# A change to a kernel

A Trainium2 kernel in raw Bass. Each change is traced through the code before it is run; then its result is given, and at the end why.

## The inputs

From the reference program:

~~~python
kernel_name = 'mk_lm_tower_d1_tok_ids512_r4_60e75c'
~~~

The reference program's inputs, by name, type and shape:

~~~text
x: int32 [32, 128]
L0_tok_token_emb: float32 [128, 128]
L0_tok_time_lin_w: float32 [64]
L0_tok_time_lin_b: float32 [64]
L0_tok_time_w: float32 [64]
L0_tok_time_b: float32 [64]
L0_tok_vel_w1: float32 [64]
L0_tok_vel_b1: float32 [64]
L0_tok_vel_w2: float32 [128, 64]
L0_tok_vel_b2: float32 [128]
L0_tok_vel_ln_g: float32 [128]
L0_tok_vel_ln_b: float32 [128]
L0_tok_dur_lin_w: float32 [64]
L0_tok_dur_lin_b: float32 [64]
L0_tok_dur_w: float32 [64]
L0_tok_dur_b: float32 [64]
L0_attn_W_qkv: float32 [128, 384]
L0_attn_b_qkv: float32 [384]
L0_attn_W_proj: float32 [128, 128]
L0_attn_b_proj: float32 [128]
L0_ffn_Ws: float32 [128, 8]
L0_ffn_bs: float32 [8]
L0_ffn_W1: float32 [8, 128, 512]
L0_ffn_b1: float32 [8, 512]
L0_ffn_W2: float32 [8, 512, 128]
L0_ffn_b2: float32 [8, 128]
~~~

## The kernel

This version passes the check below. Parts that the changes do not touch are left out, as marked.

~~~python
from contextlib import ExitStack
import concourse.bass as bass
import numpy as np
from concourse import mybir
ALU = mybir.AluOpType
ACT = mybir.ActivationFunctionType
AX = mybir.AxisListType
F32 = mybir.dt.float32
I32 = mybir.dt.int32
U32 = mybir.dt.uint32
BF16 = mybir.dt.bfloat16
F16 = mybir.dt.float16
P = 128
D = 128
H = 8
DH = D // H
HALF = D // 2
E = 8
F = 512
FC = F // P
TOKENS = 32 * 128
CAT, TIME0, NOTE0, VEL0, DUR0, VOCAB = 128, 128, 378, 410, 418, 668
TIME_STEPS = DUR_STEPS = 250
VEL_BINS = 32
ROWS = VOCAB + 1
TILES = -(-ROWS // P)
LAST = ROWS - (TILES - 1) * P
PAIRS = TILES // 2
NOTES_AND_VEL = VEL0 // P
VEL_AT = VEL0 % P
N_VEL = DUR0 - VEL0
EPS = 1e-5
SCALE = DH ** -0.5
BLOCKS = (ROWS - E) // P + E
HEAD_MM = 4
TAIL_MM = 4
BACK_DMA = BLOCKS - TAIL_MM
WIDE = 2 * D + 1
BIAS_ROWS = 65
JOBS = TOKENS // P
MM_JOBS = 17
DMA_JOBS = JOBS - MM_JOBS
MM_TOKENS = MM_JOBS * P
DMA_TOKENS = DMA_JOBS * P
TWO_PI_BELOW = 6.283185
ROUND = 1.5 * 2.0 ** 23
PHASE_ROWS = 7
DATA_ROWS = 4
def vocabulary_rows():
    v = np.arange(TILES * P)
    rows = np.zeros((PHASE_ROWS, TILES * P), np.float32)
    time = (v >= TIME0) & (v < NOTE0)
    note = (v >= NOTE0) & (v < VEL0)
    dur = (v >= DUR0) & (v < VOCAB)
    rows[0, time] = (v[time] - TIME0).astype(np.float32) / np.float32(TIME_STEPS)
    rows[1, time] = 1.0
    rows[2, dur] = (v[dur] - DUR0).astype(np.float32) / np.float32(DUR_STEPS)
    rows[3, dur] = 1.0
    rows[4, note] = (v[note] - NOTE0) // 12
    rows[5, note] = (v[note] - NOTE0) % 12
    rows[6, note] = 1.0
    return rows[:, P:]
def pitch_rows():
    i = np.arange(D // 4)
    rows = np.zeros((PHASE_ROWS - DATA_ROWS, D), np.float32)
    rows[0, 0::4] = rows[0, 1::4] = 2.0 ** -i / (2 * np.pi)
    rows[1, 2::4] = rows[1, 3::4] = (i + 1) / 12
    rows[2, 1::2] = 1 / 4
    return rows
def build(nc, x_dma, x_mm, phases, vel, vel_scale, consts, token_emb, weights, rows, w1, w2, b2, out):
    rows_by_expert = nc.dram_tensor("rows_by_expert", [ROWS + P - 1, WIDE], F32)
    row_slots = nc.dram_tensor("row_slots", [P * TILES, 1], U32)
    y_blocks = nc.dram_tensor("y_blocks", [BLOCKS * P, D], F32)
    y_early = nc.dram_tensor("y_early", [BACK_DMA * P + 1, D], F32)
    LOAD_ORDER = (4, 5, 6, 0, 1, 7, 2, 8, 3, 9, 10, 11, 12)
    SINE_TILES = ((1, 2, HALF), (2, 4, 0), (4, 6, HALF))
    WARM_0, WARM_A, WARM_B, WARM_C, WARM_D, WARM_E, WARM_F, WARM_G = 4, 0, 2, 1, 6, 8, 1, 4
    PAIR_ORDER = (0, 2, 1)
    with ExitStack() as ctx:
        def sb(name, shape, dt=F32):
            return ctx.enter_context(nc.sbuf_tensor(name, shape, dt))
        def sem(name):
            return ctx.enter_context(nc.semaphore(name))
# ... lines 84 to 114 left out
        block_no = sb("block_no", [1, BLOCKS])
        row_no = sb("row_no", [P, BLOCKS])
        slot_no = sb("slot_no", [P, HEAD_MM * P])
        h = sb("h", [P, TILES, D])
# ... lines 119 to 154 left out
        slot = sb("slot", [P, TILES, 1])
        slot_int = sb("slot_int", [P, TILES, 1], U32)
        slot_back = sb("slot_back", [P, TILES, 1], U32)
        head_pick = sb("head_pick", [P, TILES, HEAD_MM * P])
        diag = sb("diag", [P, TILES, P], F16)
        slot_row = sb("slot_row", [P, ROWS], F16)
        tail_pick = head_pick.rearrange("p t n -> p (t n)")[:, 0:TAIL_MM * ROWS].rearrange("p (i n) -> p i n", n=ROWS)
        ended = sb("ended", [1, BLOCKS, E - 1])
        skipped = sb("skipped", [1, BLOCKS, E - 1])
        padding = sb("padding", [1, 1, E])
        sums = sb("sums", [1, 2, BLOCKS, 1])
        block_expert = sb("block_expert", [1, BLOCKS], I32)
        block_row = sb("block_row", [1, BLOCKS], I32)
        xb = sb("xb", [P, BLOCKS, WIDE])
        xT = sb("xT", [P, 2, P])
        w1_now = sb("w1_now", [P, 3, F + FC])
        act_hid = sb("act_hid", [P, 2, FC, P])
        y = sb("y", [P, BLOCKS, D])
        y_row = sb("y_row", [P, TILES, D])
        tab = sb("tab", [P, TILES, D])
        tab3 = sb("tab3", [P, TILES, 3, D], BF16)
        tok_row = sb("tok_row", [P, DMA_JOBS])
        tok_tile = sb("tok_tile", [P, DMA_JOBS])
        tok = sb("tok", [P, DMA_JOBS], U32)
        tok_slot = sb("tok_slot", [P, DMA_JOBS], U32)
        mm_tok = sb("mm_tok", [P, MM_TOKENS], F16)
        pick = sb("pick", [P, TILES, MM_TOKENS], BF16)
        spent = attention.rearrange("p i t d -> p (i t) d")
        got, made = spent[:, 0:DMA_JOBS], spent[:, DMA_JOBS:JOBS]
        scratch = sb("scratch", [1, 8])
        ps = ctx.enter_context(nc.psum_tensor("ps", [P, 8, 512], F32))
        ps_phase = [ps[:, g, :].rearrange("p (t n) -> p t n", t=2)[:, :, 0:D + HALF] for g in range(PAIRS)]
        ps_vel = ps[:, 4, 0:P]
        ps_zv = [ps[:, g, :].rearrange("p (t k n) -> p t k n", t=2, k=2) for g in range(PAIRS)]
        ps_o = [ps[:, g, 0:2 * P].rearrange("p (t n) -> p t n", n=P) for g in range(PAIRS)]
        ps_turn = [ps[:, PAIRS + g, 0:2 * P].rearrange("p (t n) -> p t n", n=P) for g in range(PAIRS)]
        ps_gate_wb = ps[:, 6, 256:256 + 2 * E].rearrange("p (k e) -> p k e", e=E)
        ps_gate = ps[:, 6, 0:TILES * E].rearrange("p (t e) -> p t e", e=E)
        ps_rank = ps[:, 6, 64:64 + 2 * (TILES + 1) * E].rearrange("p (k t e) -> p k t e", k=2, e=E)
        ps_idle = ps[:, 7, :]
        ps_xT = [ps[:, i, 0:P] for i in (0, 1)]
        ps_hid = [ps[:, i, :].rearrange("p (c n) -> p c n", n=P) for i in (2, 3)]
        ps_y = [ps[:, i, 0:P] for i in (4, 5)]
# ... lines 198 to 258 left out
        block_in = [sem(f"block_in{b}") for b in range(BLOCKS)]
        xT_ps = sem("xT_ps")
        xT_done = sem("xT_done")
        w1_staged = sem("w1_staged")
        up_done = sem("up_done")
        gelu_done = sem("gelu_done")
        down_done = sem("down_done")
        y_done = sem("y_done")
        y_read = sem("y_read")
        zero_row_out = sem("zero_row_out")
        early_out = sem("early_out")
        y_out = sem("y_out")
        experts_done = sem("experts_done")
        slots_out = sem("slots_out")
        tok_slots = sem("tok_slots")
        y_back = [sem(f"y_back{t}") for t in range(TILES)]
        tab_done = sem("tab_done")
        high_done = sem("high_done")
        rest_done = sem("rest_done")
        mid_done = sem("mid_done")
        low_done = sem("low_done")
        tok_done = sem("tok_done")
        pick_done = sem("pick_done")
        picked = sem("picked")
        made_done = sem("made_done")
        DMA_PARTS = ((0, 5), (5, 9), (9, DMA_JOBS - 2), (DMA_JOBS - 2, DMA_JOBS - 1), (DMA_JOBS - 1, DMA_JOBS))
        rows_got = [sem(f"rows_got{i}") for i in range(len(DMA_PARTS))]
        out_done = sem("out_done")
        MM_BANK = 4
        MM_BANKS = -(-MM_JOBS // MM_BANK)
        ctx.enter_context(nc.allow_low_precision("sums of small whole numbers are exact"))
        def last_rows(t):
            return P if t < TILES - 1 else LAST
        block = ctx.enter_context(nc.Block())
        @block.sync
        def _(sp):
            sp.dma_start(ph_in[:, :], phases[:, :]).then_inc(phases_in, 16)
            sp.dma_start(rw[:, :], rows[:, :]).then_inc(rw_in, 16)
            sp.dma_start(h[:, 0, :], token_emb[:, :]).then_inc(emb_in, 16)
            sp.dma_start(w[:, :], weights[:, :]).then_inc(w_in, 16)
            sp.dma_start(con[:, :, :], consts[:, :, :]).then_inc(con_in, 16)
            sp.dma_start(vel_gb[:, :, :], vel_scale[:, :, :]).then_inc(scale_in, 16)
            sp.dma_start(tok_in[:, :], x_dma[:, :]).then_inc(tok_loaded, 16)
            sp.dma_start(mm_in[:, :], x_mm.broadcast_to([P, MM_TOKENS])).then_inc(mm_loaded, 16)
            sp.dma_start(w1_sb[:, :, :], w1[:, :, :]).then_inc(w1_in, 16)
            sp.dma_start(w2_sb[:, :, :, :], w2[:, :, :, :]).then_inc(w2_in, 16)
            sp.dma_start(b2_sb[:, :, :], b2.broadcast_to([P, E, D])).then_inc(b2_in, 16)
            sp.wait_ge(zeros_set, 1)
            zero_rows = zeros.bitcast(F32)
            sp.dma_start(rows_by_expert.ap()[ROWS:, :], zero_rows[0:P - 1, :]).then_inc(slack_out, 16)
            sp.dma_start(y_early.ap()[BACK_DMA * P:, :], zero_rows[0:1, 0:D]).then_inc(zero_row_out, 16)
            sp.wait_ge(slot_done, 1)
            sp.dma_start(row_slots.rearrange("(p t) n -> p (t n)", p=P), slot_int[:, :, 0]).then_inc(slots_out, 16)
            sp.wait_ge(blocks_done, 1)
            sp.wait_ge(slack_out, 16)
            sp.wait_ge(rows_sorted, TILES * 16)
            for b in LOAD_ORDER:
                a = D if b < HEAD_MM else 0
                row = sp.value_load(block_row[0:1, b:b + 1], min_val=0, max_val=ROWS - 1)
                sp.dma_start(xb[:, b, a:], rows_by_expert.ap()[bass.ds(row, P), a:]).then_inc(block_in[b], 16)
            for b in range(BLOCKS):
                sp.wait_ge(y_done, b + 1)
                if b < BACK_DMA:
                    sp.dma_start(y_early.ap()[b * P:(b + 1) * P, :], y[:, b, :]).then_inc(early_out, 16)
                sp.dma_start(y_blocks.ap()[b * P:(b + 1) * P, :], y[:, b, :]).then_inc(y_out, 16)
            for c, (a, b) in enumerate(DMA_PARTS):
                sp.wait_ge(rows_got[c], (b - a) * 16)
                sp.dma_start(out[0:DMA_TOKENS, :].rearrange("(p j) n -> p j n", p=P)[:, a:b, :],
                             got[:, a:b, :]).then_inc(out_done, 16)
            sp.wait_ge(out_done, 16 * (len(DMA_PARTS) + MM_BANKS))
        @block.gpsimd
        def _(pool):
            seq = [0]
            def then(ins):
                seq[0] += 1
                ins.then_inc(pool_seq, 1)
                pool.wait_ge(pool_seq, seq[0])
            pool.memset(neg_half[:, :], -0.5)
            pool.memset(ones[:, :], 1.0)
            pool.memset(ones_bf[:, :], 1.0)
            pool.memset(nil[:, :], 0.0)
            pool.memset(onehot[:, TILES - 1, :], 0.0)
            pool.memset(less[:, TILES - 1, :], 0.0)
            pool.memset(block_start[:, 0, 0:1], 0.0)
            pool.iota(tie_rank[:, :], [[-1, E]], base=E, channel_multiplier=0, allow_small_or_imprecise_dtypes=True)
            pool.iota(expert_no[:, :], [[1, E]], base=0, channel_multiplier=0, allow_small_or_imprecise_dtypes=True)
            pool.iota(block_no[:, :], [[1, BLOCKS]], base=0, channel_multiplier=0,
                      allow_small_or_imprecise_dtypes=True)
            pool.iota(slot_no[:, :], [[1, HEAD_MM * P]], base=0, channel_multiplier=0,
                      allow_small_or_imprecise_dtypes=True)
            pool.iota(row_no[:, :], [[P, BLOCKS]], base=0, channel_multiplier=1,
                      allow_small_or_imprecise_dtypes=True).then_inc(consts_set, 1)
            pool.wait_ge(consts_set, 1)
            n_var = [0]
            def inverse_root(n, at, m, r):
                n_var[0] += 1
                pool.wait_ge(var_done, n_var[0])
                k = at.stop - at.start
                then(pool.tensor_scalar(ve[0:n, at, 0], m[0:n, at, 1], EPS, 0.0, ALU.add, ALU.add))
                pool.tensor_tensor(r[0:n, at, 0], ve[0:n, at, 0], neg_half[0:n, 0:k], ALU.pow).then_inc(rstd_done, 1)
            def residual(i, g):
                a = slice(2 * g, 2 * g + 2)
                pool.wait_ge(x1_done, i + 1)
                pool.tensor_tensor(hx[:, a, :], h[:, a, :], x1[:, a, :], ALU.add).then_inc(hx_done, 1)
            def pair_root(g, m, r):
                inverse_root(P, slice(2 * g, 2 * g + 2), m, r)
            pair_root(PAIR_ORDER[0], mv, rstd)
            pair_root(PAIR_ORDER[1], mv, rstd)
            inverse_root(HALF, slice(TILES, TILES + 1), mv, rstd)
            residual(0, PAIR_ORDER[0])
            pair_root(PAIR_ORDER[2], mv, rstd)
            residual(1, PAIR_ORDER[1])
# ... lines 371 to 374 left out
            for t in (2 * PAIR_ORDER[-1], 2 * PAIR_ORDER[-1] + 1):
                ins = pool.tensor_scalar(x2[:, t, :], h2[:, t, :], mv2[:, t, 0:1], rstd2[:, t, :],
                                         ALU.subtract, ALU.mult)
            ins.then_inc(x2_done, 1)
            pool.wait_ge(source_done, 1)
            pool.wait_ge(pmax_done, 1)
            pool.wait_ge(x2_done, PAIRS)
            for t in range(TILES):
                n = last_rows(t)
                pool.indirect_dma_start(
                    out=rows_by_expert.ap()[:, :], out_offset=bass.IndirectOffsetOnAxis(ap=source[0:n, t, :], axis=0),
                    in_=wide_rows[0:n, t, :], in_offset=None).then_inc(rows_sorted, 16)
            pool.wait_ge(tok_done, 1)
            pool.wait_ge(slots_out, 16)
            for j in range(DMA_JOBS):
                pool.indirect_dma_start(
                    out=tok_slot[:, j:j + 1], out_offset=None, in_=row_slots.ap()[:, :],
                    in_offset=bass.IndirectOffsetOnAxis(ap=tok[:, j:j + 1], axis=0)).then_inc(tok_slots, 16)
            pool.wait_ge(zero_row_out, 16)
            pool.wait_ge(early_out, BACK_DMA * 16)
            for t in range(TILES):
                n = last_rows(t)
                pool.indirect_dma_start(
                    out=y_row[0:n, t, :], out_offset=None, in_=y_early.ap()[:, :],
                    in_offset=bass.IndirectOffsetOnAxis(ap=slot_back[0:n, t, :], axis=0)).then_inc(y_back[t], 16)
            pool.wait_ge(tok_slots, DMA_JOBS * 16)
            pool.wait_ge(y_out, BLOCKS * 16)
            for c, (a, b) in enumerate(DMA_PARTS):
                for j in range(a, b):
                    pool.indirect_dma_start(
                        out=got[:, j, :], out_offset=None, in_=y_blocks.ap()[:, :],
                        in_offset=bass.IndirectOffsetOnAxis(ap=tok_slot[:, j:j + 1], axis=0)).then_inc(rows_got[c], 16)
        @block.scalar
        def _(act):
# ... lines 409 to 415 left out
            def sines(i):
                g = PAIR_ORDER[i]
                a, b, c = SINE_TILES[g]
                act.wait_ge(frac_done, i + 1)
                ins = act.activation(h[:, a:b, c:], frac[:, a:b, c:], ACT.Sin, scale=TWO_PI_BELOW)
                if c == HALF:
                    act.wait_ge(phases_done, i + 1)
                    ins = act.activation(h[:, a:b, 0:HALF], ps_phase[g][:, a - 2 * g:, D:], ACT.Copy)
                ins.then_inc(sines_done, 1)
            sines(0)
            act.wait_ge(bias_part, 1)
            act.activation(bias3[0:32, :], part[0:32, :], ACT.Copy)
            act.wait_ge(bias_rest, 1)
            act.activation(second[64:, :], rest[64:, :], ACT.Copy).then_inc(bias_second, 1)
            sines(1)
            act.activation(bias3[32:64, :], rest[32:64, :], ACT.Copy).then_inc(bias_done, 1)
            def x1T_copy(i, g):
                act.wait_ge(x1T_ps, i + 1)
                act.activation(x1T[:, 2 * g:2 * g + 2, :], ps_turn[g], ACT.Copy).then_inc(x1T_done, 1)
            def exps(i, g):
                act.wait_ge(zs_done, i + 1)
                act.activation(prob[:, 2 * g:2 * g + 2, :], zs[:, 2 * g:2 * g + 2, :], ACT.Exp,
                               scale=SCALE).then_inc(exp_done, 1)
            def attT_copy(i, g):
                act.wait_ge(attT_ps, i + 1)
                act.activation(attT[:, 2 * g:2 * g + 2, :], ps_turn[g], ACT.Copy).then_inc(attT_done, 1)
            def h2T_copy(i, g):
                act.wait_ge(h2T_ps, i + 1)
                act.activation(h2T[:, 2 * g:2 * g + 2, :], ps_turn[g], ACT.Copy).then_inc(h2T_done, 1)
            x1T_copy(0, PAIR_ORDER[0])
            sines(2)
# ... lines 447 to 452 left out
            def xT_copy(b):
                act.wait_ge(xT_ps, b + 1)
                if b >= 2:
                    act.wait_ge(up_done, b - 1)
                act.activation(xT[:, b % 2, :], ps_xT[b % 2], ACT.Copy).then_inc(xT_done, 1)
            def gelu(b):
                act.wait_ge(up_done, b + 1)
                if b >= 2:
                    act.wait_ge(down_done, b - 1)
                for c in range(FC):
                    act.activation(act_hid[:, b % 2, c, :], ps_hid[b % 2][:, c, :], ACT.Gelu,
                                   bias=w1_now[:, b % 3, F + c:F + c + 1]).then_inc(gelu_done, 1)
            act.activation(scratch[:, 3:4], zeros[0:1, 0:1], ACT.Gelu)
            xT_copy(0)
            for b in range(BLOCKS):
                if b + 1 < BLOCKS:
                    xT_copy(b + 1)
                gelu(b)
            def high(t):
                n = last_rows(t)
                act.wait_ge(tab_done, t + 1)
                act.activation(tab3[0:n, t, 0, :], tab[0:n, t, :], ACT.Copy).then_inc(high_done, 1)
            def mid(t):
                n = last_rows(t)
                act.wait_ge(rest_done, t + 1)
                act.activation(tab3[0:n, t, 1, :], tab[0:n, t, :], ACT.Copy).then_inc(mid_done, 1)
            high(0)
            for t in range(TILES):
                if t + 1 < TILES:
                    high(t + 1)
                mid(t)
            for c in range(MM_BANKS):
                a, b = c * MM_BANK, min(c * MM_BANK + MM_BANK, MM_JOBS)
                act.wait_ge(picked, c + 1)
                act.activation(made[:, a:b, :], ps[:, c, 0:(b - a) * D].rearrange("p (j n) -> p j n", n=D),
                               ACT.Copy).then_inc(made_done, 1)
                act.wait_ge(made_done, c + 1)
                act.dma_start(out[DMA_TOKENS:, :].rearrange("(p j) n -> p j n", p=P)[:, a:b, :],
                              made[:, a:b, :]).then_inc(out_done, 16)
        @block.tensor
        def _(pe):
            def keep_warm(n):
                for _ in range(n):
                    pe.matmul(ps_idle, zeros[:, 0:P], zeros[:, 0:F], start=True, stop=True)
            pe.wait_ge(zeros_set, 1)
            keep_warm(6)
            pe.wait_ge(phases_in, 16)
            pe.wait_ge(cols_scaled, 1)
            for g in PAIR_ORDER:
                a, b, c = SINE_TILES[g]
                for t in range(a, b):
                    mm = pe.matmul(ps_phase[g][:, t - 2 * g, c:], row_basis[:, (t - 1) * P:t * P], phase_cols[:, c:],
                                   start=True, stop=True)
                mm.then_inc(phases_done, 1)
            pe.wait_ge(vel_hidden, 1)
            pe.matmul(ps_vel, vel_hid, vel_w2, start=True, stop=True).then_inc(vel_out, 1)
            keep_warm(WARM_0)
            pe.wait_ge(consts_set, 1)
            pe.wait_ge(bias_done, 2)
            def x1_turn(i, g):
                if i == 0:
                    pe.wait_ge(con_in, 16)
                    keep_warm(WARM_A)
                pe.wait_ge(x1_done, i + 1)
                for t in range(2):
                    mm = pe.transpose(ps_turn[g][:, t, :], x1[:, 2 * g + t, :], ident)
                mm.then_inc(x1T_ps, 1)
                bias = b_zv.rearrange("p (t m) -> p t m", t=1)
                pe.matmul(ps_zv[g].rearrange("p t k n -> p t (k n)"), ones_bf[0:BIAS_ROWS, :],
                          bias.broadcast_to([BIAS_ROWS, 2, 2 * D]), start=True, stop=False, skip_group_check=True)
            def scores(i, g):
                if i == 0:
                    pe.wait_ge(wz_done, 1)
                pe.wait_ge(x1T_done, i + 1)
                for t in range(2):
                    mm = pe.matmul(ps_zv[g][:, t, :, :].rearrange("p k n -> p (k n)"), x1T[:, 2 * g + t, :],
                                   w_zv, start=False, stop=True, skip_group_check=True)
                mm.then_inc(zv_done, 1)
            def att_turn(i, g):
                keep_warm(WARM_B)
                pe.wait_ge(att_done, i + 1)
                for t in range(2):
                    mm = pe.transpose(ps_turn[g][:, t, :], att[:, 2 * g + t, :], ident)
                mm.then_inc(attT_ps, 1)
                pe.matmul(ps_o[g], ones_bf[0:BIAS_ROWS, :],
                          b_proj.rearrange("p (t n) -> p t n", t=1).broadcast_to([BIAS_ROWS, 2, D]),
                          start=True, stop=False, skip_group_check=True)
            def project(i, g):
                pe.wait_ge(attT_done, i + 1)
                for t in range(2):
                    mm = pe.matmul(ps_o[g][:, t, :], attT[:, 2 * g + t, :], w_proj, start=False, stop=True,
                                   skip_group_check=True)
                mm.then_inc(o_done, 1)
            def h2_turn(i, g):
                keep_warm(WARM_C)
                pe.wait_ge(h2_done, i + 1)
                for t in range(2):
                    mm = pe.transpose(ps_turn[g][:, t, :], h2[:, 2 * g + t, :], ident)
                mm.then_inc(h2T_ps, 1)
            def gate(i, g):
                pe.wait_ge(h2T_done, i + 1)
                if i == 0:
                    pe.wait_ge(gate_copied, 1)
                for t in range(2 * g, 2 * g + 2):
                    mm = pe.matmul(ps_gate[:, t, :], h2T[:, t, :], gate_wb[:, 0, :], start=True, stop=True)
                if i == PAIRS - 1:
                    mm.then_inc(gate_done, 1)
            def fill(i, g):
                keep_warm((WARM_F, WARM_G)[i])
            def gate_weights(i, g):
                pe.matmul(ps_gate_wb[:, 1, :], ones_bf[0:BIAS_ROWS, :], b_gate, start=True, stop=True)
                pe.wait_ge(w_in, 16)
                pe.wait_ge(center_done, 1)
                pe.matmul(ps_gate_wb[:, 0, :], center[:, :], w_gate, start=True, stop=True).then_inc(gate_ready, 1)
            for step, i in ((x1_turn, 0), (fill, 0), (scores, 0), (x1_turn, 1), (scores, 1), (gate_weights, 0),
                            (fill, 1), (x1_turn, 2), (scores, 2), (att_turn, 0), (project, 0), (att_turn, 1),
# ... lines 569 to 574 left out
            def both(ap, n):
                return ap.rearrange("p (k t) e -> p k t e", k=1).broadcast_to([P, 2, n, E])
            pe.matmul(ps_rank[:, :, 0:TILES, :], upper_bf[:, :], both(onehot, TILES), start=True, stop=False,
                      skip_group_check=True)
            for s in range(1, TILES + 1):
                mm = pe.matmul(ps_rank[:, :, s:TILES + 1, :], ones_bf[:, :], both(onehot[:, 0:TILES + 1 - s, :],
                               TILES + 1 - s), start=False, stop=False, skip_group_check=True)
            pe.wait_ge(less_done, 1)
            for s in range(TILES):
                mm = pe.matmul(ps_rank[:, 1, 0:TILES, :], ones_bf[:, :],
                               less[:, s:s + 1, :].broadcast_to([P, TILES, E]), start=False, stop=(s == TILES - 1),
                               skip_group_check=True)
            mm.then_inc(rank_done, 1)
            pe.wait_ge(w2_in, 16)
            def turn(b):
                if b >= 2:
                    pe.wait_ge(xT_done, b - 1)
                if b < HEAD_MM:
                    for t in range(TILES):
                        n = last_rows(t)
                        pe.wait_ge(head_picks, min(b, 2) * TILES + t + 1)
                        mm = pe.matmul(ps_xT[b % 2], x2[0:n, t, :], head_pick[0:n, t, b * P:(b + 1) * P],
                                       start=(t == 0), stop=(t == TILES - 1))
                    mm.then_inc(xT_ps, 1)
                else:
                    pe.wait_ge(block_in[b], 16)
                    pe.transpose(ps_xT[b % 2], xb[:, b, 0:D], ident).then_inc(xT_ps, 1)
            def up(b):
                pe.wait_ge(w1_staged, b + 1)
                pe.wait_ge(xT_done, b + 1)
                if b >= 2:
                    pe.wait_ge(gelu_done, FC * (b - 1))
                for c in range(FC):
                    mm = pe.matmul(ps_hid[b % 2][:, c, :], w1_now[:, b % 3, c * P:(c + 1) * P], xT[:, b % 2, :],
                                   start=True, stop=True)
                mm.then_inc(up_done, 1)
            def down(b, e):
                if b >= 2:
                    pe.wait_ge(y_read, b - 1)
                for c in range(FC):
                    pe.wait_ge(gelu_done, FC * b + c + 1)
                    mm = pe.matmul(ps_y[b % 2], act_hid[:, b % 2, c, :], w2_sb[:, bass.ds(e, 1), c, :],
                                   start=(c == 0), stop=(c == FC - 1))
                mm.then_inc(down_done, 1)
            def spread_slots():
                pe.wait_ge(diag_done, 1)
                across = diag.rearrange("p t n -> p (t n)")
                for a, b in ((0, 512), (512, ROWS)):
                    mm = pe.matmul(ps_slot[:, a:b], ones[:, :], across[:, a:b], start=True, stop=True)
                mm.then_inc(slot_row_ps, 1)
            def back(b):
                pe.wait_ge(y_done, b + 1)
                pe.wait_ge(tail_picks, 1 + TAIL_MM)
                for t in range(TILES):
                    n = last_rows(t)
                    mm = pe.matmul(ps_back[0:n, t, :], tail_pick[:, b - BACK_DMA, t * P:t * P + n], y[:, b, :],
                                   start=(b == BACK_DMA and t % 4 == 0), stop=(b == BLOCKS - 1),
                                   skip_group_check=True)
                if b == BLOCKS - 1:
                    mm.then_inc(back_ps, 1)
            keep_warm(WARM_E)
            pe.wait_ge(x2_done, PAIRS)
            turn(0)
            turn(1)
            pe.wait_ge(experts_done, 1)
            up(0)
            for b in range(BLOCKS):
                e = pe.value_load(block_expert[0:1, b:b + 1], min_val=0, max_val=E - 1)
                if b + 1 < BLOCKS:
                    up(b + 1)
                if b + 2 < BLOCKS:
                    turn(b + 2)
                down(b, e)
                if b == 1:
                    spread_slots()
            for b in range(BACK_DMA, BLOCKS):
                back(b)
            for banks in ((0, 1),) + tuple((c,) for c in range(2, MM_BANKS)):
                for t in range(TILES):
                    n = last_rows(t)
                    if banks[0] == 0:
                        pe.wait_ge(pick_done, t + 1)
                    for k in range(3):
                        if banks[0] == 0:
                            pe.wait_ge((high_done, mid_done, low_done)[k], t + 1)
                        for c in banks:
                            for j in range(c * MM_BANK, min(c * MM_BANK + MM_BANK, MM_JOBS)):
                                mm = pe.matmul(ps[:, c, (j % MM_BANK) * D:(j % MM_BANK + 1) * D],
                                               pick[0:n, t, j * P:(j + 1) * P], tab3[0:n, t, k, :],
                                               start=(t == 0 and k == 0 and j % MM_BANK == 0),
                                               stop=(t == TILES - 1 and k == 2), skip_group_check=True)
                            if t == TILES - 1 and k == 2:
                                mm.then_inc(picked, 1)
        @block.vector
        def _(dve):
            seq = [0]
            def then(ins):
                seq[0] += 1
                ins.then_inc(dve_seq, 1)
                dve.wait_ge(dve_seq, seq[0])
            def tick(ins):
                seq[0] += 1
                ins.then_inc(dve_seq, 1)
                return seq[0]
            def after(n):
                dve.wait_ge(dve_seq, n)
            n_root = [0]
            def root_ready():
                n_root[0] += 1
                dve.wait_ge(rstd_done, n_root[0])
            dve.memset(zeros[:, :].bitcast(U32), 0).then_inc(zeros_set, 1)
            dve.wait_ge(phases_in, 16)
            dve.tensor_scalar(phase_cols[0:DATA_ROWS, 0:D], phase_cols[0:DATA_ROWS, 0:D], float(1 / (2 * np.pi)), None,
                              ALU.mult).then_inc(cols_scaled, 1)
            def fraction(i):
                g = PAIR_ORDER[i]
                a, b, c = SINE_TILES[g]
                phase = ps_phase[g][:, a - 2 * g:, c:D]
                dve.wait_ge(phases_done, i + 1)
                then(dve.tensor_scalar(turns[:, a:b, c:], phase, ROUND, ROUND, ALU.add, ALU.subtract))
                dve.tensor_tensor(frac[:, a:b, c:], phase, turns[:, a:b, c:], ALU.subtract).then_inc(frac_done, 1)
            def stat(src, m, g):
                for t in (2 * g, 2 * g + 1):
                    ins = dve.bn_stats(stats[:, t, :], src[:, t, :])
                then(ins)
                for t in (2 * g, 2 * g + 1):
                    ins = dve.bn_aggr(m[:, t, :], stats[:, t, :])
                ins.then_inc(var_done, 1)
            def norm(src, m, r, dst, done, g):
                for t in (2 * g, 2 * g + 1):
                    ins = dve.tensor_scalar(dst[:, t, :], src[:, t, :], m[:, t, 0:1], r[:, t, :],
                                            ALU.subtract, ALU.mult)
                ins.then_inc(done, 1)
            def stat1(i, g):
                stat(h, mv, g)
            def norm1(i, g):
                root_ready()
                norm(h, mv, rstd, x1, x1_done, g)
            def heads(ap):
                return ap.rearrange("p t (h d) -> p t h d", d=DH)
            def wide(ap):
                return ap.broadcast_to([P, 2, H, DH])
            def shift(i, g):
                a = slice(2 * g, 2 * g + 2)
                dve.wait_ge(zv_done, i + 1)
                z = heads(ps_zv[g][:, :, 0, :])
                then(dve.tensor_reduce(zmax[:, a, :, :], z, AX.X, ALU.max))
                dve.tensor_tensor(heads(zs[:, a, :]), z, wide(zmax[:, a, :, :]), ALU.subtract).then_inc(zs_done, 1)
            def weigh(i, g):
                a = slice(2 * g, 2 * g + 2)
                dve.wait_ge(exp_done, i + 1)
                dve.tensor_reduce(zsum[:, a, :, :], heads(prob[:, a, :]), AX.X, ALU.add).then_inc(zsum_done, 1)
                dve.tensor_tensor(pv[:, a, :], prob[:, a, :], ps_zv[g][:, :, 1, :], ALU.mult).then_inc(pv_done, 1)
            def share(i, g):
                a = slice(2 * g, 2 * g + 2)
                dve.wait_ge(zsum_done, i + 1)
                dve.reciprocal(zrec[:, a, :, :], zsum[:, a, :, :]).then_inc(zrec_done, 1)
                dve.wait_ge(pv_done, i + 1)
                dve.wait_ge(zrec_done, i + 1)
                dve.tensor_tensor(heads(att[:, a, :]), heads(pv[:, a, :]), wide(zrec[:, a, :, :]),
                                  ALU.mult).then_inc(att_done, 1)
            def stat2(i, g):
                dve.wait_ge(o_done, i + 1)
                dve.wait_ge(hx_done, i + 1)
                a = slice(2 * g, 2 * g + 2)
                dve.tensor_tensor(h2[:, a, :], hx[:, a, :], ps_o[g], ALU.add).then_inc(h2_done, 1)
                dve.wait_ge(h2_done, i + 1)
                stat(h2, mv2, g)
            def norm2(i, g):
                root_ready()
                norm(h2, mv2, rstd2, x2, x2_done, g)
# ... lines 746 to 750 left out
            dve.wait_ge(bias_part, 1)
            dve.tensor_tensor(rest[:, :], row, part[:, :], ALU.subtract).then_inc(bias_rest, 1)
            fraction(1)
            dve.wait_ge(sines_done, 1)
            dve.wait_ge(emb_in, 16)
            stat1(0, PAIR_ORDER[0])
            dve.wait_ge(bias_second, 1)
            dve.tensor_tensor(bias3[64:, :], rest[64:, :], second[64:, :], ALU.subtract).then_inc(bias_done, 1)
            dve.wait_ge(sines_done, 2)
            stat1(1, PAIR_ORDER[1])
            norm1(0, PAIR_ORDER[0])
            dve.wait_ge(w_in, 16)
            dve.tensor_tensor(w[:, D:2 * D], w[:, 0:D], w[:, D:2 * D], ALU.subtract).then_inc(wz_done, 1)
            fraction(2)
            n = HALF
# ... lines 766 to 783 left out
            dve.wait_ge(con_in, 16)
            dve.tensor_scalar(center[:, :], ident, -1 / D, None, ALU.add).then_inc(center_done, 1)
            def gate_copy(i, g):
                dve.wait_ge(gate_ready, 1)
                dve.tensor_copy(gate_wb[:, :, :], ps_gate_wb).then_inc(gate_copied, 1)
# ... lines 789 to 800 left out
            then(dve.tensor_tensor(best[:, :, :], logits[:, :, :], wide_max, ALU.is_equal))
            dve.tensor_tensor(lshift[:, :, :], logits[:, :, :], wide_max, ALU.subtract).then_inc(lshift_done, 1)
            dve.wait_ge(consts_set, 1)
            then(dve.tensor_tensor(best[:, :, :], best[:, :, :],
# ... lines 805 to 820 left out
            after(rounded)
            rounded = tick(dve.tensor_scalar(n_blocks[:, :], n_blocks[:, :], ROUND, ROUND, ALU.add, ALU.subtract))
            after(placed)
            dve.tensor_reduce(source[:, :, :], place[:, 1, :, :], AX.X, ALU.add).then_inc(source_done, 1)
            after(rounded)
            then(dve.tensor_tensor_scan(block_start[:, 0, 1:], n_blocks[:, :], nil[:, :], 0.0, ALU.add, ALU.add))
            placed = tick(dve.scalar_tensor_tensor(
                place[:, 0, :, :], block_start[:, :, 0:E].broadcast_to([P, TILES, E]), float(P),
                ps_rank[:, 0, 0:TILES, :], ALU.mult, ALU.add))
            grid = [1, BLOCKS, E - 1]
            number = block_no.rearrange("p (b e) -> p b e", e=1)
            compared = tick(dve.tensor_tensor(ended[:, :, :], number.broadcast_to(grid),
                                              block_start[0:1, :, 1:E].broadcast_to(grid), ALU.is_ge))
            after(placed)
            placed = tick(dve.tensor_tensor(place[:, 0, :, :], place[:, 0, :, :], onehot[:, :, :], ALU.mult))
            after(compared)
            dve.tensor_reduce(block_expert.rearrange("p (b e) -> p b e", e=1), ended[:, :, :], AX.X, ALU.add
                              ).then_inc(experts_done, 1)
            after(placed)
            then(dve.tensor_reduce(slot[:, :, :], place[:, 0, :, :], AX.X, ALU.add))
            def head_picking(a, b):
                for t in range(TILES):
                    dve.tensor_scalar(head_pick[:, t, a * P:b * P], slot_no[:, a * P:b * P], slot[:, t, :], None,
                                      ALU.is_equal).then_inc(head_picks, 1)
            dve.wait_ge(experts_done, 1)
            dve.wait_ge(w1_in, 16)
            dve.wait_ge(b2_in, 16)
            def expert(b):
                return dve.value_load(block_expert[0:1, b:b + 1], min_val=0, max_val=E - 1)
            def stage(b, e):
                if b >= 3:
                    dve.wait_ge(up_done, b - 2)
                    dve.wait_ge(gelu_done, FC * (b - 2))
                dve.tensor_copy(w1_now[:, b % 3, :], w1_sb[:, bass.ds(e, 1), :].rearrange("p a n -> p (a n)")
                                ).then_inc(w1_staged, 1)
            def add_bias(b, e):
                dve.wait_ge(down_done, b + 1)
                dve.tensor_tensor(y[:, b, :], ps_y[b % 2], b2_sb[:, bass.ds(e, 1), :].rearrange("p a n -> p (a n)"),
                                  ALU.add).then_inc(y_read, 1)
            def weigh_and_add(b):
                dve.wait_ge(y_read, b + 1)
                dve.wait_ge(block_in[b], 16)
                dve.scalar_tensor_tensor(y[:, b, :], y[:, b, :], xb[:, b, 2 * D:], xb[:, b, D:2 * D],
                                         ALU.mult, ALU.add).then_inc(y_done, 1)
            head_picking(0, 1)
            experts = [expert(0)]
# ... lines 867 to 872 left out
            dve.tensor_copy(slot_int[:, :, :], slot[:, :, :])
            dve.tensor_scalar(slot_back[:, :, :], slot[:, :, :], float(BACK_DMA * P), None, ALU.min
                              ).then_inc(slot_done, 1)
            then(dve.scalar_tensor_tensor(padding[:, 0, :], n_blocks[0:1, :], -float(P), ps_rank[0:1, 0, TILES, :],
                                          ALU.mult, ALU.add))
            then(dve.tensor_tensor(skipped[:, :, :], ended[:, :, :], padding[:, :, 0:E - 1].broadcast_to(grid),
                                   ALU.mult))
            then(dve.tensor_reduce(sums[:, 0, :, :], skipped[:, :, :], AX.X, ALU.add))
            then(dve.scalar_tensor_tensor(sums[:, 1, :, :], number, float(P), sums[:, 0, :, :], ALU.mult, ALU.add))
            dve.tensor_scalar(block_row[:, :], sums[:, 1, :, 0], float(ROWS - 1), None, ALU.min).then_inc(blocks_done, 1)
            head_picking(2, HEAD_MM)
            experts.append(expert(3))
            dve.wait_ge(tok_loaded, 16)
            then(dve.tensor_scalar(tok_row[:, :], tok_in[:, :], float(VOCAB), 0.0, ALU.min, ALU.max))
            then(dve.tensor_scalar(tok_tile[:, :], tok_row[:, :], -(P - 1) / 2, 1 / P, ALU.add, ALU.mult))
            then(dve.tensor_scalar(tok_tile[:, :], tok_tile[:, :], ROUND, ROUND, ALU.add, ALU.subtract))
            then(dve.tensor_scalar(tok_row[:, :], tok_row[:, :], float(TILES), None, ALU.mult))
            dve.scalar_tensor_tensor(tok[:, :], tok_tile[:, :], float(1 - P * TILES), tok_row[:, :],
                                     ALU.mult, ALU.add).then_inc(tok_done, 1)
            def slots_diagonal():
                for t in range(TILES):
                    ins = dve.tensor_scalar(diag[:, t, :], ident, slot[:, t, :], None, ALU.mult)
                ins.then_inc(diag_done, 1)
            def clip_tokens():
                dve.wait_ge(mm_loaded, 16)
                then(dve.tensor_scalar(mm_tok[:, :], mm_in[:, :], float(VOCAB), 0.0, ALU.min, ALU.max))
            def copy_slots():
                dve.wait_ge(slot_row_ps, 1)
                dve.tensor_copy(slot_row[:, :], ps_slot).then_inc(tail_picks, 1)
            def tail_picking(i):
                if i == 0:
                    dve.wait_ge(tail_picks, 1)
                    dve.wait_ge(xT_ps, HEAD_MM)
                dve.tensor_scalar(tail_pick[:, i, :], slot_row[:, :], row_no[:, BACK_DMA + i:BACK_DMA + i + 1], None,
                                  ALU.is_equal).then_inc(tail_picks, 1)
            def picking(t):
                dve.tensor_scalar(pick[:, t, :], mm_tok[:, :], row_no[:, t:t + 1], None, ALU.is_equal
                                  ).then_inc(pick_done, 1)
            def spare(b):
                if b == 0:
                    slots_diagonal()
                elif b == 1:
                    clip_tokens()
                    picking(0)
                elif b == 2:
                    copy_slots()
                    tail_picking(0)
                elif b == 3:
                    for i in range(1, TAIL_MM):
                        tail_picking(i)
                elif b < 3 + TILES:
                    picking(b - 3)
            weighed_at = {6: (0, 1), 7: (2, 3), 8: (4, 5, 6), 9: (7, 8, 9)}
            for b in range(BLOCKS):
                if b + 4 < BLOCKS:
                    experts.append(expert(b + 4))
                if b + 3 < BLOCKS:
                    stage(b + 3, experts[b + 3])
                add_bias(b, experts[b])
                for k in weighed_at.get(b, (b,) if b > 9 else ()):
                    weigh_and_add(k)
                spare(b)
            def join(t):
                n = last_rows(t)
                dve.wait_ge(y_back[t], 16)
                dve.tensor_tensor(tab[0:n, t, :], ps_back[0:n, t, :], y_row[0:n, t, :], ALU.add).then_inc(tab_done, 1)
            def rest_of(t):
                n = last_rows(t)
                dve.wait_ge(high_done, t + 1)
                dve.tensor_tensor(tab[0:n, t, :], tab[0:n, t, :], tab3[0:n, t, 0, :], ALU.subtract
                                  ).then_inc(rest_done, 1)
            def low(t):
                n = last_rows(t)
                dve.wait_ge(mid_done, t + 1)
                dve.tensor_tensor(tab3[0:n, t, 2, :], tab[0:n, t, :], tab3[0:n, t, 1, :], ALU.subtract
                                  ).then_inc(low_done, 1)
            dve.wait_ge(back_ps, 1)
            join(0)
            for t in range(TILES + 1):
                if t + 1 < TILES:
                    join(t + 1)
                if t < TILES:
                    rest_of(t)
                if t >= 1:
                    low(t - 1)
def kernel(**inputs):
    import numpy as _np
    import concourse.bacc as _bacc
    from concourse.bass_utils import run_bass_kernel_spmd as _run
    a = {k.removeprefix("L0_"): _np.asarray(v) for k, v in inputs.items()}
    f32 = _np.float32
    x = a["x"].reshape(-1)
    sines = _np.zeros((PHASE_ROWS, D + HALF), f32)
    for k, name in enumerate(("time_lin_w", "time_lin_b", "dur_lin_w", "dur_lin_b")):
        sines[k, D:] = a["tok_" + name]
    for k, name in enumerate(("time_w", "time_b", "dur_w", "dur_b")):
        sines[k, HALF:D] = a["tok_" + name]
# ... lines 970 to 985 left out
    arrays = {
        "x_dma": x[:DMA_TOKENS].reshape(P, DMA_JOBS),
        "x_mm": x[DMA_TOKENS:].reshape(P, MM_JOBS).T.reshape(1, MM_TOKENS),
        "phases": _np.concatenate([vocabulary_rows(), sines], 1),
        "vel": vel,
# ... lines 991 to 996 left out
        "w2": a["ffn_W2"].reshape(E, FC, P, D).transpose(2, 0, 1, 3),
        "b2": a["ffn_b2"][None],
    }
    nc = _bacc.Bacc("TRN2", target_bir_lowering=False, num_devices=1)
    args = []
    for name in arrays:
        arrays[name] = _np.ascontiguousarray(arrays[name])
        args.append(nc.dram_tensor(name, arrays[name].shape, mybir.dt.from_np(arrays[name].dtype),
                                   kind="ExternalInput").ap())
    args.append(nc.dram_tensor("out", (TOKENS, D), F32, kind="ExternalOutput").ap())
# ... lines 1007 to 1010 left out
~~~

## The check

Each version is built for the chip and then run in the instruction-level simulator with its race detector on. The run must end, and the outputs must be finite and agree with the reference within bounds. A version can fail by a data race, a semaphore race, a deadlock, NaN or inf, wrong values, a read of memory that it has not written, or a refusal by the build. The simulator fills memory that was never written with NaN and refuses most reads of bytes that still belong to an earlier tile. The race detector takes semaphore waits and drains, with what follows from them, as order. Queue order serves between TensorE's matmuls and transposes, except in the row-tile case below; on another engine it does not order a compute instruction's write after an earlier compute instruction's read, whatever the distance. It also counts as data races, when nothing orders them, two engines on one PSUM bank and 32-partition quadrant, reads included; two matmuls from different row tiles of one tiling mode into one bank and quadrant; and two Pool instructions in which different Q7 cores both read or both write the same 16 partitions, the cores being counted from each operand's start partition. A wait on an engine's compute instruction covers its earlier compute instructions. Most reads of SBUF or PSUM bytes last written under another tensor's name are refused, padding included.

## Change 1, to the kernel above

~~~diff
--- before.py
+++ after.py
@@ -25,6 +25,7 @@
 ROWS = VOCAB + 1
 TILES = -(-ROWS // P)
 LAST = ROWS - (TILES - 1) * P
+QUARTER = 32
 PAIRS = TILES // 2
 NOTES_AND_VEL = VEL0 // P
 VEL_AT = VEL0 % P
@@ -38,7 +39,7 @@
 WIDE = 2 * D + 1
 BIAS_ROWS = 65
 JOBS = TOKENS // P
-MM_JOBS = 17
+MM_JOBS = 18
 DMA_JOBS = JOBS - MM_JOBS
 MM_TOKENS = MM_JOBS * P
 DMA_TOKENS = DMA_JOBS * P
@@ -173,6 +174,8 @@
         y_row = sb("y_row", [P, TILES, D])
         tab = sb("tab", [P, TILES, D])
         tab3 = sb("tab3", [P, TILES, 3, D], BF16)
+        last3 = sb("last3", [3 * QUARTER, D], BF16)
+        last_no = sb("last_no", [3 * QUARTER, 1])
         tok_row = sb("tok_row", [P, DMA_JOBS])
         tok_tile = sb("tok_tile", [P, DMA_JOBS])
         tok = sb("tok", [P, DMA_JOBS], U32)
@@ -277,6 +280,7 @@
         rest_done = sem("rest_done")
         mid_done = sem("mid_done")
         low_done = sem("low_done")
+        last_done = sem("last_done")
         tok_done = sem("tok_done")
         pick_done = sem("pick_done")
         picked = sem("picked")
@@ -346,6 +350,7 @@
                       allow_small_or_imprecise_dtypes=True)
             pool.iota(slot_no[:, :], [[1, HEAD_MM * P]], base=0, channel_multiplier=0,
                       allow_small_or_imprecise_dtypes=True)
+            pool.memset(last3[:, :], 0.0)
             pool.iota(row_no[:, :], [[P, BLOCKS]], base=0, channel_multiplier=1,
                       allow_small_or_imprecise_dtypes=True).then_inc(consts_set, 1)
             pool.wait_ge(consts_set, 1)
@@ -471,11 +476,15 @@
             def high(t):
                 n = last_rows(t)
                 act.wait_ge(tab_done, t + 1)
+                if t == TILES - 1:
+                    act.activation(last3[0:n, :], tab[0:n, t, :], ACT.Copy).then_inc(last_done, 1)
                 act.activation(tab3[0:n, t, 0, :], tab[0:n, t, :], ACT.Copy).then_inc(high_done, 1)
             def mid(t):
                 n = last_rows(t)
                 act.wait_ge(rest_done, t + 1)
                 act.activation(tab3[0:n, t, 1, :], tab[0:n, t, :], ACT.Copy).then_inc(mid_done, 1)
+                if t == TILES - 1:
+                    act.activation(last3[QUARTER:QUARTER + n, :], tab[0:n, t, :], ACT.Copy).then_inc(last_done, 1)
             high(0)
             for t in range(TILES):
                 if t + 1 < TILES:
@@ -651,19 +660,23 @@
                 back(b)
             for banks in ((0, 1),) + tuple((c,) for c in range(2, MM_BANKS)):
                 for t in range(TILES):
-                    n = last_rows(t)
                     if banks[0] == 0:
                         pe.wait_ge(pick_done, t + 1)
-                    for k in range(3):
+                    last = t == TILES - 1
+                    for k in range(1 if last else 3):
+                        if banks[0] == 0 and last:
+                            pe.wait_ge(last_done, 2)
                         if banks[0] == 0:
-                            pe.wait_ge((high_done, mid_done, low_done)[k], t + 1)
+                            pe.wait_ge((high_done, mid_done, low_done)[2 if last else k], t + 1)
                         for c in banks:
                             for j in range(c * MM_BANK, min(c * MM_BANK + MM_BANK, MM_JOBS)):
+                                tokens = slice(j * P, (j + 1) * P)
                                 mm = pe.matmul(ps[:, c, (j % MM_BANK) * D:(j % MM_BANK + 1) * D],
-                                               pick[0:n, t, j * P:(j + 1) * P], tab3[0:n, t, k, :],
-                                               start=(t == 0 and k == 0 and j % MM_BANK == 0),
-                                               stop=(t == TILES - 1 and k == 2), skip_group_check=True)
-                            if t == TILES - 1 and k == 2:
+                                               pick[0:3 * QUARTER, t, tokens] if last else pick[:, t, tokens],
+                                               last3[:, :] if last else tab3[:, t, k, :],
+                                               start=(t == 0 and k == 0 and j % MM_BANK == 0), stop=last,
+                                               skip_group_check=True)
+                            if last:
                                 mm.then_inc(picked, 1)
         @block.vector
         def _(dve):
@@ -894,6 +907,9 @@
                     ins = dve.tensor_scalar(diag[:, t, :], ident, slot[:, t, :], None, ALU.mult)
                 ins.then_inc(diag_done, 1)
             def clip_tokens():
+                for k in range(3):
+                    at = slice(k * QUARTER, (k + 1) * QUARTER)
+                    dve.tensor_scalar(last_no[at, :], row_no[at, TILES - 1:TILES], float(-k * QUARTER), None, ALU.add)
                 dve.wait_ge(mm_loaded, 16)
                 then(dve.tensor_scalar(mm_tok[:, :], mm_in[:, :], float(VOCAB), 0.0, ALU.min, ALU.max))
             def copy_slots():
@@ -906,8 +922,8 @@
                 dve.tensor_scalar(tail_pick[:, i, :], slot_row[:, :], row_no[:, BACK_DMA + i:BACK_DMA + i + 1], None,
                                   ALU.is_equal).then_inc(tail_picks, 1)
             def picking(t):
-                dve.tensor_scalar(pick[:, t, :], mm_tok[:, :], row_no[:, t:t + 1], None, ALU.is_equal
-                                  ).then_inc(pick_done, 1)
+                n, number = (P, row_no[:, t:t + 1]) if t < TILES - 1 else (3 * QUARTER, last_no[:, :])
+                dve.tensor_scalar(pick[0:n, t, :], mm_tok[0:n, :], number, None, ALU.is_equal).then_inc(pick_done, 1)
             def spare(b):
                 if b == 0:
                     slots_diagonal()
@@ -944,8 +960,8 @@
             def low(t):
                 n = last_rows(t)
                 dve.wait_ge(mid_done, t + 1)
-                dve.tensor_tensor(tab3[0:n, t, 2, :], tab[0:n, t, :], tab3[0:n, t, 1, :], ALU.subtract
-                                  ).then_inc(low_done, 1)
+                dst = tab3[:, t, 2, :] if t < TILES - 1 else last3[2 * QUARTER:2 * QUARTER + n, :]
+                dve.tensor_tensor(dst, tab[0:n, t, :], tab3[0:n, t, 1, :], ALU.subtract).then_inc(low_done, 1)
             dve.wait_ge(back_ps, 1)
             join(0)
             for t in range(TILES + 1):
~~~

### Trace

1. Inventory in diff order.
- `QUARTER = 32` is new.
- `MM_JOBS` goes from 17 to 18. DMA_JOBS becomes 14, MM_TOKENS 2304, DMA_TOKENS 1792.
- `last3` [96,128] BF16 and `last_no` [96,1] F32 are new SBUF tensors.
- `last_done` is a new semaphore.
- Pool gains `memset(last3, 0)` in front of the `row_no` iota.
- ACT `high` and `mid` at t=5 each gain a copy into `last3` that increments `last_done`.
- The PE pick loop uses one K=96 matmul for the last tile instead of three with K=29. It waits for `last_done` 2 and `low_done` 6.
- DVE `clip_tokens` gains three writes to `last_no`. `picking(5)` covers 96 partitions. `low(5)` writes `last3[64:93]`.

2. Constants: ROWS=669, TILES=6, LAST=669-640=29, BLOCKS=(661//128)+8=13. DMA_PARTS becomes (0,5),(5,9),(9,12),(12,13),(13,14). All ranges are non-empty and cover 0..14. MM_BANKS is ceil(18/4)=5, as it was for 17. The final wait is therefore still 16*(5+5)=160 on `out_done`.

3. Do the host and device layouts still agree? Host: `x[DMA_TOKENS:].reshape(P, 18).T`, so position j*128+p holds token 1792+18p+j. Device: `out[DMA_TOKENS:, :].rearrange("(p j) n -> p j n")` with 2304=128*18 rows gives the same index. For the other part, 1792=128*14. They agree.

4. `spent` is split as `got` 0:14 and `made` 14:32. The total is 32 as before. Slot 14 moves from gathered rows to the ACT copy. ACT writes it only after `picked`, which follows PE waits on `low_done` and thus `tab_done`, and `join` waits `y_back`, issued by Pool after its `x2_done` wait. Earlier use of `attention` by DVE or Pool is behind that chain. The shape of `attention` is left out, but its demand has not changed.

5. PSUM bank 4: c=4 now has j=16 (columns 0:128) and j=17 (128:256). With `start=(t == 0 and k == 0 and j % MM_BANK == 0)`, j=16 has start and clears the whole bank's bits; j=17 follows with bits clear and overwrites, then accumulates. The Trainium skill's PSUM page says that is how disjoint columns in one bank work. Could columns 128:256 still be in use by another engine? `ps_y[0]` is bank 4, last read by `add_bias(12)`; PE waits for `y_done` 13 in `back(12)` before the picks. Bank 4 was already written by j=16 at the same moment, and hazards go by bank, so the wider region adds none. ACT reads 0:256 for c=4 after `picked` 5. The location of `ps_back` is left out; any join read is complete before bank 4's round, because PE has by then waited `low_done` 6.

6. Values in `last_no`. `row_no[p,5]` = 640+p. For k=0, partition q gives 640+q. For k=1, partition 32+q gives 672+q-32=640+q. For k=2, partition 64+q gives 704+q-64=640+q. All three quarters carry 640..671. Tokens clip to at most 668, so q=29..31 never match. F16 represents 668 exactly.

7. Is `last_no` visible when `picking(5)` reads it? The writes come at b=1 in `clip_tokens`, followed by `then(dve.tensor_scalar(mm_tok...))`, whose `dve_seq` wait also covers earlier Vector instructions. `picking(5)` runs at b=8. Before b=1, DVE has executed `dve.wait_ge(consts_set, 1)`, which closes the read of `row_no`.

8. Operand legality of those writes: starts 0, 32, 64, each 32 partitions, input and output in the same quadrant. `picking(5)` uses inputs `mm_tok[0:96]` and scalar `last_no` at partition 0, output `pick[0:96,5]`. Neither has two SBUF tensor inputs, so the hang condition in the Trainium skill's VectorE page does not arise.

9. The zero rows of `last3`: Pool memsets 96 partitions, then the iota increments `consts_set`; that wait covers the memset. PE waits `consts_set` early on. Does ACT's write to `last3[0:29]` follow the memset? `high(5)` waits `tab_done` 6, incremented by DVE after its own `consts_set` wait, so it is ordered. Rows 29..31, 61..63 and 93..95 stay finite zero. Pool cores both write only from start partition 0, so their partition shares match.

10. `high(5)`: ACT reads `tab[0:29,5]` into `last3[0:29]`, then copies into `tab3[...,0]` with `high_done` 6. DVE `rest_of(5)` overwrites `tab` in place after `high_done` 6. The first copy is the earlier ACT instruction, so the wait covers its read. The order of the two copies matters here, and it is the safe one.

11. `mid(5)`: here the new copy comes after the `mid_done` instruction. Does DVE overwrite `tab` after `mid_done` 6? `low(5)` only reads `tab` and `tab3[...,1]` and writes `last3[64:93]`. No further write to `tab` exists. ACT writes 32:61 and DVE 64:93 concurrently, on disjoint partitions. The overtaken copy is instead guarded for PE by `last_done` 2.

12. Cross-quadrant outputs: ACT reads partitions 0:29 and writes 32:61; DVE reads two inputs starting at 0 and writes from 64. Both fit within one quadrant. The VectorE hold rule treats output quadrant separately from the inputs and the hang rule concerns inputs only. For ScalarE the Trainium skill does not say that output and input must share a start; each operand has its own start address. Nothing printed refuses this.

13. PE at t=5, banks (0,1): waits `pick_done` 6, `last_done` 2, `low_done` 6. `last_done` gets exactly two ACT increments, so value 2 means both. `low_done` 6 means `last3[64:93]` landed. Removed waits are `high_done` 6 and `mid_done` 6; the data they guarded in `tab3[5]` is no longer read by PE. For c=2..4 the same bytes are read later on PE without new waits, already ordered.

14. Deadlock? `last_done` 2 needs `mid(5)`, which needs `rest_done` 6, which needs `high_done` 6. None needs PE's pick matmuls. `picked` increments once per bank under `if last`, giving 5 in total for ACT's five waits.

15. Numerics: `last3` holds the same high, mid and low BF16 parts as before, times one-hot 1.0. One K=96 sum equals the three K=29 sums up to fp32 order. For t<5, `last_rows` is 128, so full-partition slices are the same. `tab3[:,5,2]` is unwritten and unread.

16. The K=96 operands both start at partition 0 with 96 rows, BF16 each. Row placement begins at row 0, as does K=128; the kernel already mixes K=65 and K=128 into one bank in `x1_turn` and `scores`.

17. Space: `pick` +1536 B, `mm_tok` +256 B, `mm_in` a few hundred, `last3` 256 B, `last_no` a few bytes. Growth is about 2.5 KiB. The full total cannot be formed from the printed lines, but the large printed and implied tensors stay well below 208 KiB.

18. Weighing: no fault followed from any step. The riskiest new access is PE reading `last3[32:61]`, written by an ACT copy issued after the `mid_done` increment; `pe.wait_ge(last_done, 2)` closes it. Residual risk lies in the cross-quadrant ACT output and unseen space. The forecast is a pass.

Verdict before the run: it passes the check (chance of passing: 91 in 100).

### Result

The version passed the check.

## Why change 1 passed

A near version failed with a data race:

~~~text
RaceCondition: Serialization hazard (Pool instruction with Q7 core 2 writing SBUF partitions 32-47 then Pool instruction with Q7 core 0 writing SBUF partitions 32-47): the earlier instruction is Pool instruction #16 and engine Pool is only synchronized with Pool instructions through #4 when the current instruction issues; two Q7 cores both reading, or both writing, the same 16 SBUF partitions at the same time can corrupt data and hang the Pool engine (seen on trn2 hardware). Make the Pool engine wait for the earlier instruction's completion before it issues the current one.
Earlier instruction:
[cut]
~~~

From that version to this one:

~~~diff
--- before.py
+++ after.py
@@ -40,5 +40,5 @@
 BIAS_ROWS = 65
 JOBS = TOKENS // P
-MM_JOBS = 17
+MM_JOBS = 18
 DMA_JOBS = JOBS - MM_JOBS
 MM_TOKENS = MM_JOBS * P
@@ -351,7 +351,4 @@
             pool.iota(slot_no[:, :], [[1, HEAD_MM * P]], base=0, channel_multiplier=0,
                       allow_small_or_imprecise_dtypes=True)
-            for k in range(3):
-                pool.iota(last_no[k * QUARTER:(k + 1) * QUARTER, :], [[0, 1]], base=(TILES - 1) * P,
-                          channel_multiplier=1, allow_small_or_imprecise_dtypes=True)
             pool.memset(last3[:, :], 0.0)
             pool.iota(row_no[:, :], [[P, BLOCKS]], base=0, channel_multiplier=1,
@@ -911,4 +908,7 @@
                 ins.then_inc(diag_done, 1)
             def clip_tokens():
+                for k in range(3):
+                    at = slice(k * QUARTER, (k + 1) * QUARTER)
+                    dve.tensor_scalar(last_no[at, :], row_no[at, TILES - 1:TILES], float(-k * QUARTER), None, ALU.add)
                 dve.wait_ge(mm_loaded, 16)
                 then(dve.tensor_scalar(mm_tok[:, :], mm_in[:, :], float(VOCAB), 0.0, ALU.min, ALU.max))
~~~

The easiest place to break was the start value of `last_no`, which needs rows 0, 32 and 64 each to begin at 640. This version fills it on the Vector engine: `dve.tensor_scalar(last_no[at, :], row_no[at, TILES - 1:TILES], float(-k * QUARTER), None, ALU.add)`. Row 32+q gets 672+q-32 and row 64+q gets 704+q-64, both 640+q. `then(...)` on `mm_tok` in `clip_tokens` orders these writes before `picking(5)`, and the earlier `dve.wait_ge(consts_set, 1)` orders the read of `row_no`.

The near version made the same values with three Pool iotas on `last_no[k * QUARTER:(k + 1) * QUARTER, :]`. Cores are counted from the operand's start partition, so the iota starting at 32 has core 0 on partitions 32-47. A write starting at 0 has core 2 there. The message names exactly those cores, with Pool synchronized only through #4. The pair is not named by operand; likely it is the `slot_no` iota and the k=1 iota, as nothing printed makes Pool wait between them. The deciding rule comes from the check and the message, which also says trn2 hardware showed the hazard.

Here the neighbouring Pool writes, `memset(last3[:, :], 0.0)` included, start at partition 0, so each core keeps its own 16 partitions. The chip itself was not run.

The trace in hindsight. The forecast was right. Steps 7 and 9 decided it: the first orders `last_no` on the Vector engine, the second notes that the `last3` memset and the iota start at partition 0, so their core shares match. Step 6 recounts correctly to 640+q in all three quarters. Step 18 ranked the `last_done` wait as riskiest, whereas the near run failed on Pool core shares, closed in step 9.

The result settles the doubts of step 12 (outputs at partitions 32 and 64 with inputs at 0) and step 17 (space) for this build and simulator. Steps 4, 5 and 17 rested partly on left-out lines: the shape of `attention`, the place of `ps_back` and the space total.

To carry over. When a change fills partition slices that start away from 0, check which engine writes them: on Pool, cores are counted from each operand's start partition, so a neighbouring Pool write that puts another core on the same 16 partitions needs a completion wait or an explicit drain between them.
